# A change to a kernel

A Trainium2 kernel in raw Bass. Each change is traced through the code before it is run; then its result is given, and at the end why.

## The inputs

From the reference program:

~~~python
kernel_name = 'mk_seq_preln_d2_jaxref_r8_9f8cfd'
~~~

The reference program's inputs, by name, type and shape:

~~~text
L0_attn_x: float32 [4, 512, 256]
L0_attn_q_kernel: float32 [16, 256, 128]
L0_attn_kv_kernel: float32 [2, 8, 256, 128]
L0_attn_out_kernel: float32 [16, 128, 256]
L0_attn_q_norm_scale: float32 [128]
L0_attn_k_norm_scale: float32 [128]
L0_ffn_gate_w: float32 [16, 256]
L0_ffn_w1: float32 [16, 352, 256]
L0_ffn_w2: float32 [16, 256, 176]
L0_ffn_shared_w1: float32 [704, 256]
L0_ffn_shared_w2: float32 [256, 352]
L1_attn_Wq: float32 [256, 256]
L1_attn_Wk: float32 [256, 256]
L1_attn_Wv: float32 [256, 256]
L1_attn_Wo: float32 [256, 256]
L1_attn_bo: float32 [256]
L1_ffn_w1: float32 [1024, 256]
L1_ffn_b1: float32 [1024]
L1_ffn_w2: float32 [256, 1024]
L1_ffn_b2: float32 [256]
~~~

## The kernel

This version passes the check below. Parts that the changes do not touch are left out, as marked.

~~~python
from contextlib import ExitStack
import concourse.bass as bass
from concourse import mybir
F32 = mybir.dt.float32
F32R = mybir.dt.float32r
BF16 = mybir.dt.bfloat16
ALU = mybir.AluOpType
ACT = mybir.ActivationFunctionType
AX = mybir.AxisListType
I32 = mybir.dt.int32
P = 128
BATCHES, SEQ, D = 4, 512, 256
TT = SEQ // P
KT = D // P
NTILES = BATCHES * TT
LN_EPS = 1e-5
HEADS0, KV0, HD0 = 16, 8, 128
RMS_EPS = 1e-6
ATTN_SCALE0 = 0.08838834764831845
GROUPS = KV0
STEPS = GROUPS * TT
OLDER_STEPS = STEPS - GROUPS
K_RING, V_RING, PROB_RING, PART_RING = 2 * GROUPS, 4 * GROUPS, 4, 4
LAST_LAG = 10
CHUNKS, STAGES = GROUPS + 4, 3
EXPERTS, INTER, TOP_K, SHARED = 16, 176, 6, 352
FEATS = EXPERTS * INTER + SHARED
FT = -(-FEATS // P)
ROUTE, ROUTED = 17, 16
SHARED_TILES = SHARED // P
WEIGHTED = FT - SHARED_TILES
C_RING = 3
SG_RING = 3
PIECE = 32
HEADS1, HD1 = 16, 16
PAIRS = HEADS1 // 2
HEADS_T = P // HD1
PAIRS_T = HEADS_T // 2
VW = 32
MAX_ROW = 48
STACK_RING = 4
COPIES = ((0, 0, 1), (0, 1, 0))
STACK_ROWS, HEAD_ROWS = 3 * HD1, 64
STACKED = 2 * 16
KEPT_COPIES = 2 * 3 * 16
S1_RING = 3
SCALE1 = 0.25
RAW_USES, FIRST_USES, LAST_USES = 8, 4, 6
DFF = 1024
HT = DFF // P
H_RING = 3
QUANT_EPS = 1e-8
def build(nc, dram, out):
    with ExitStack() as ctx:
        def sem(name):
            return ctx.enter_context(nc.semaphore(name))
        def sb(name, shape, dt=F32, where=None):
            return (where or ctx).enter_context(nc.sbuf_tensor(name, shape, dt))
        ps = ctx.enter_context(nc.psum_tensor("ps", [P, 8, 512], F32))
        copies, comb_rows = dram["copies"], dram["comb_rows"]
        x_res = sb("x_res", [P, NTILES, D])
        xn = sb("xn", [P, TT, D])
        xnT = [sb(f"xnT_{part}", [P, KT, SEQ], F32R) for part in ("hi", "lo")]
        yT = sb("yT", [P, KT, SEQ])
        ident = sb("ident", [P, P])
        bn_st = sb("bn_st", [P, TT, 6])
        bn_mv = sb("bn_mv", [P, TT, 2])
        ln_ve = sb("ln_ve", [P, TT])
        ln_rs = sb("ln_rs", [P, TT])
        minus_half = sb("minus_half", [P, 16])
        eps_sum = sb("eps_sum", [P, 3])
        spare = sb("spare", [P, 2])
        part_a = ExitStack()
        wqkv = [sb(f"wqkv_{part}", [P, GROUPS, KT, 4 * P], F32R, part_a) for part in ("hi", "lo")]
        wo = [sb(f"wo0_{part}", [P, HEADS0, D], F32R, part_a) for part in ("hi", "lo")]
        ident_b = sb("ident_b", [P, P], BF16, part_a)
        idle = sb("idle", [P, 1], where=part_a)
        causal = sb("causal", [P, 2, P], BF16, part_a)
        older = sb("older", [P, 2, P], I32, part_a)
        qks = sb("qks", [P, 3, P], where=part_a)
        cos3 = sb("cos3", [P, TT, 3, P], where=part_a)
        sin3 = sb("sin3", [P, TT, 3, P], where=part_a)
        v0 = sb("v0", [P, V_RING, P], where=part_a)
        ssum = sb("ssum", [P, 2, 3], where=part_a)
        msq = sb("msq", [P, 2, 3], where=part_a)
        rms = sb("rms", [P, 2, 3], where=part_a)
        qkT = sb("qkT", [P, K_RING, 3, P], where=part_a)
        nmax = sb("nmax", [P, 2, 2], where=part_a)
        psums = sb("psums", [P, 2, 2], where=part_a)
        rsums = sb("rsums", [P, 2, 2], where=part_a)
        prob = yT[:].rearrange("p a (b h f) -> p (a b) h f", b=2, h=2)
        probT = sb("probT", [P, 2, 2, P], where=part_a)
        parted = sb("parted", [P, PART_RING, 2, 2, P], where=part_a)
# ... lines 94 to 194 left out
        scored, merged, max_ready, prob_ready = sem("scored"), sem("merged"), sem("max_ready"), sem("prob_ready")
        inv_ready = sem("inv_ready")
        normed = sem("normed")
        prob_turned, probT_ready, probT_parted = sem("prob_turned"), sem("probT_ready"), sem("probT_parted")
        attended, enc_high, enc_split = sem("attended"), sem("enc_high"), sem("enc_split")
# ... lines 200 to 224 left out
        def wait(eng, s, value):
            if not (isinstance(value, int) and value <= 0):
                eng.wait_ge(s, value)
        def alone(m):
            return m % STEPS < GROUPS
        def with_older(m):
            return m // STEPS * OLDER_STEPS + max(m % STEPS - GROUPS + 1, 0)
# ... lines 232 to 234 left out
        def slot_age(j):
            age = 1
            while sg_slot(j - age) != sg_slot(j):
                age += 1
            return age
        def owners(m):
            owner = [EXPERTS if f < SHARED else min((f - SHARED) // INTER, EXPERTS - 1) for f in range(m * P, m * P + P)]
            starts = [f for f in range(P) if f == 0 or owner[f] != owner[f - 1]]
            return [(owner[f], f, end) for f, end in zip(starts, starts[1:] + [P])]
        c_slot = lambda m: (m - SHARED_TILES) % C_RING
        def c_count(m):
            return 16 * sum(len(owners(i)) for i in range(SHARED_TILES, m + 1) if c_slot(i) == c_slot(m))
        C_COUNTS = [max(c_count(m) for m in range(SHARED_TILES, FT) if c_slot(m) == s) for s in range(C_RING)]
        def c_last(b, m):
            before = [i for i in range(SHARED_TILES, FT) if c_slot(i) == c_slot(m)]
            at = before.index(m)
            return b * WEIGHTED + before[at - 1] - SHARED_TILES + 1 if at else (b - 1) * WEIGHTED + before[-1] - SHARED_TILES + 1
        def s1_slot(p):
            return 1 if p % (2 * TT * PAIRS) == 2 * TT * PAIRS - 1 else p % (2 * TT * PAIRS) % S1_RING
        def s1_age(p):
            age = 1
            while s1_slot(p - age) != s1_slot(p):
                age += 1
            return age
        def raw_before(b):
            if isinstance(b, int) and b in (0, BATCHES):
                return -2 if b == 0 else FIRST_USES + RAW_USES * (BATCHES - 2) + LAST_USES
            return b * RAW_USES - (RAW_USES - FIRST_USES)
        MLP_AFTER = {2: (0,), 3: (1, 2, 3, 4, 5, 6, 7, 8)}
# ... lines 264 to 271 left out
            def load_chunk(j):
                if j >= STAGES + GROUPS:
                    sp.wait_ge(wo_split, j - STAGES - GROUPS + 1)
                elif j >= STAGES:
                    sp.wait_ge(wqkv_split, j - STAGES + 1)
                src = dram["wqkv"][:, j] if j < GROUPS else dram["wo0"][:, 4 * (j - GROUPS):4 * (j - GROUPS) + 4, :]
                sp.dma_start(stage[:, j % STAGES, :], src.rearrange("p c f -> p (c f)")).then_inc(chunk_loaded[j % STAGES], 16)
# ... lines 279 to 300 left out
            def keep_comb(b):
                sp.wait_ge(route_step, b * ROUTE + (3 + ROUTE))
                sp.dma_start(comb_rows[b], cT[0:EXPERTS + 1, :]).then_inc(comb_kept, 16)
                sp.wait_ge(comb_kept, 16 * (b + 1))
            def spread_rows(b, m):
                if b >= 1 or m >= SHARED_TILES + C_RING:
                    sp.wait_ge(weighted, c_last(b, m))
                for row, first, end in owners(m):
                    sp.dma_start(c_rows[first:end, c_slot(m), :],
                                 comb_rows[b, row].unsqueeze(0).to_broadcast((end - first, SEQ))
                                 ).then_inc(c_loaded[c_slot(m)], 16)
# ... lines 312 to 336 left out
            def keep_copies(b, tile):
                if b >= 1:
                    for s in range(STACK_RING):
                        sp.wait_ge(stacked[s], STACKED * (2 * (b - 1) + tile + 1))
                for which in range(2):
                    if b == 0:
                        sp.wait_ge(qk1_split, 2 * tile + which + 1)
                    else:
                        sp.wait_ge(raw_used, (raw_before(b) if tile else raw_before(b - 1) + 4) + which + 1)
                    for copy, part in enumerate(COPIES[which]):
                        sp.dma_start(copies[tile, which, :, copy * HD1:(copy + 1) * HD1, :],
                                     qk1[part][:, tile, which, :].bitcast(F32)).then_inc(copies_kept[tile], 16)
            def stack_pair(b, n):
                k = b * PAIRS + n
                if n % PAIRS_T == 0:
                    sp.wait_ge(copies_kept[n // PAIRS_T], KEPT_COPIES * (b + 1))
                if k >= STACK_RING:
                    sp.wait_ge(st_ready, (k - STACK_RING + 1) * 2 * TT)
                for which, dst in enumerate((qst, kst)):
                    h = n % PAIRS_T * 2
                    sp.dma_start(dst[:, n % STACK_RING, :].bitcast(F32),
                                 copies[n // PAIRS_T, which, h:h + 2].rearrange("h r f -> (h r) f")
                                 ).then_inc(stacked[n % STACK_RING], 16)
# ... lines 360 to 371 left out
        def _(pool):
# ... lines 373 to 377 left out
            def rstd(i):
                pool.wait_ge(ln_var, i + 1)
                nc.gpsimd.tensor_tensor(ln_rs[:], ln_ve[:], minus_half[:, 0:TT], ALU.pow).then_inc(ln_rstd, 1)
            def tile_rms(b, t):
                pool.wait_ge(tile_var, b * TT + t + 1)
                nc.gpsimd.tensor_tensor(ln_rs[:, t % TT:t % TT + 1], ln_ve[:, t % TT:t % TT + 1], minus_half[:, 0:1], ALU.pow
                                        ).then_inc(tile_rstd, 1)
            def split_wo(j):
                pool.wait_ge(chunk_high, j + 1)
                c = 4 * (j - GROUPS)
                nc.gpsimd.tensor_tensor(wo[1][:, c:c + 4, :].rearrange("p h f -> p (h f)"), stage[:, j % STAGES, :],
                                        wo[0][:, c:c + 4, :].rearrange("p h f -> p (h f)"), ALU.subtract).then_inc(wo_split, 1)
            def part_probT(b, n, new, old):
                m = n - 7
                if (new if m >= 0 else old) and not alone(m):
                    kb, s, r = b * STEPS + m, m % 2, m % PART_RING
                    pool.wait_ge(probT_ready, kb + 1)
                    if old or m >= PART_RING:
                        pool.wait_ge(attended, kb - PART_RING + 1)
                    if not isinstance(b, int):
                        nc.gpsimd.tensor_tensor(idle[:], minus_half[:, 0:1], minus_half[:, 0:1], ALU.add)
                    nc.gpsimd.affine_select(parted[:, r, 0], probT[:, s], [[0, 2], [-1, P]], ALU.is_gt, 0.0,
# ... lines 400 to 415 left out
            def tables(t):
                h2 = HD0 // 2
                three = lambda table, half: table[:, t:t + 1, half].to_broadcast((P, 3, half.stop - half.start))
                nc.gpsimd.tensor_tensor(cos3[:, t], three(cos_in, slice(0, HD0)), qks[:], ALU.mult).then_inc(tables_ready, 1)
                nc.gpsimd.tensor_tensor(sin3[:, t, :, 0:h2], three(sin_in, slice(0, h2)), qks[:, :, h2:HD0], ALU.mult
                                        ).then_inc(tables_ready, 1)
                nc.gpsimd.tensor_tensor(sin3[:, t, :, h2:HD0], three(sin_in, slice(h2, HD0)), qks[:, :, 0:h2], ALU.mult
                                        ).then_inc(tables_ready, 1)
# ... lines 424 to 443 left out
            def add_bias(b):
                xs = x_res[:, b * TT:(b + 1) * TT, :]
                nc.gpsimd.tensor_tensor(xs, xs, bo1[:].unsqueeze(1).to_broadcast((P, TT, D)), ALU.add
                                        ).then_inc(bias_added, 1)
# ... lines 448 to 457 left out
            def norm_apply(i, b):
                pool.wait_ge(xn_turned, i * KT + 1)
                pool.wait_ge(ln_rstd, i + 1)
                for t in range(TT):
                    nc.gpsimd.tensor_scalar(xn[:, t, :], x_res[:, b * TT + t, :], bn_mv[:, t, 0:1], ln_rs[:, t:t + 1],
                                            ALU.subtract, ALU.mult).then_inc(xn_ready, 1)
            def low_part(b, off, parts, high, highs):
                pool.wait_ge(raw_kept, raw_before(b) + off + 1)
                pool.wait_ge(high, highs)
                nc.gpsimd.tensor_tensor(parts[1], raw[:, off % 2, :], parts[0], ALU.subtract).then_inc(raw_used, 1)
            def low_tile(b, off, batch, tile, which):
                low_part(b, off, [x[:, tile, which, :] for x in qk1], qk1_high, batch * 4 + 2 * tile + which + 1)
            def add_out(b, off, half):
                pool.wait_ge(raw_kept, raw_before(b) + off + 1)
                xs = x_res[:, (b - 1) * TT + 2 * half:(b - 1) * TT + 2 * half + 2, :].rearrange("p t d -> p (t d)")
                nc.gpsimd.tensor_tensor(xs, raw[:, off % 2, :], xs, ALU.add).then_inc(raw_used, 1)
# ... lines 474 to 498 left out
        def _(dve):
            V = nc.vector
            def x_tile(b, t):
                return x_res[:, bass.ds(b * TT + t, 1), :].rearrange("p a d -> p (a d)")
            def norm_stats(i, b, tiles=range(TT)):
                for t in tiles:
                    V.bn_stats(bn_st[:, t, :], x_tile(b, t)).then_inc(ln_stats, 1)
                if TT - 1 in tiles:
                    dve.wait_ge(ln_stats, i * TT + TT)
                    V.memset(spare[:, 0:1], 0.0)
                    for t in range(TT):
                        V.bn_aggr(bn_mv[:, t, :], bn_st[:, t, :]).then_inc(ln_aggr, 1)
                    dve.wait_ge(ln_aggr, i * TT + TT)
                    V.tensor_scalar(ln_ve[:], bn_mv[:, :, 1], LN_EPS, None, ALU.add).then_inc(ln_var, 1)
            def norm_apply(i, b, tiles=range(TT)):
                if 0 in tiles:
                    dve.wait_ge(ln_rstd, i + 1)
                    dve.wait_ge(xn_turned, i * KT + 1)
                for t in tiles:
                    V.tensor_scalar(xn[:, t, :], x_tile(b, t), bn_mv[:, t, 0:1], ln_rs[:, t:t + 1],
                                    ALU.subtract, ALU.mult).then_inc(xn_ready, 1)
            def split_xnT(i):
                for c in range(KT):
                    dve.wait_ge(xnT_high, i * KT + c + 1)
                    V.tensor_tensor(xnT[1][:, c, :], ps[:, c, :], xnT[0][:, c, :], ALU.subtract
                                    ).then_inc(xnT_ready, 1)
            V.memset(spare[:, 0:1], 0.0).then_inc(xn_turned, 1)
            def tile_stats_of(b, t):
                i = t % TT
                V.bn_stats(bn_st[:, i, :], x_tile(b, t)).then_inc(tile_stats, 1)
                dve.wait_ge(tile_stats, b * TT + t + 1)
                V.memset(spare[:, 0:1], 0.0)
                V.bn_aggr(bn_mv[:, i, :], bn_st[:, i, :]).then_inc(tile_aggr, 1)
                dve.wait_ge(tile_aggr, b * TT + t + 1)
                V.tensor_scalar(ln_ve[:, i:i + 1], bn_mv[:, i, 1:2], LN_EPS, None, ALU.add).then_inc(tile_var, 1)
            def tile_apply(b, t):
                i = t % TT
                dve.wait_ge(tile_rstd, b * TT + t + 1)
                V.tensor_scalar(xn[:, i, :], x_tile(b, t), bn_mv[:, i, 0:1], ln_rs[:, i:i + 1],
                                ALU.subtract, ALU.mult).then_inc(tile_normed, 1)
            def tile_low(b, t):
                at = slice(t % TT * P, (t % TT + 1) * P)
                dve.wait_ge(tile_high, b * TT + t + 1)
                V.tensor_tensor(xnT[1][:, :, at], ps[:, 2, 0:D].rearrange("p (c f) -> p c f", c=KT), xnT[0][:, :, at],
                                ALU.subtract).then_inc(tile_ready, 1)
            dve.wait_ge(x_loaded[0], 16)
            tile_stats_of(0, 0)
            tile_apply(0, 0)
            tile_low(0, 0)
            def split_wqkv(g):
                dve.wait_ge(chunk_high, g + 1)
                V.tensor_tensor(wqkv[1][:, g].rearrange("p c f -> p (c f)"), stage[:, g % STAGES, :],
                                wqkv[0][:, g].rearrange("p c f -> p (c f)"), ALU.subtract).then_inc(wqkv_split, 1)
            split_wqkv(0)
            dve.wait_ge(tables_loaded, 4 * 16)
            V.tensor_scalar(qks[:, 0:2, :], qks[:, 0:2, :], ATTN_SCALE0 * HD0 ** 0.5, None, ALU.mult
                            ).then_inc(scales_ready, 1)
            V.tensor_scalar(qks[:, 2, :], qks[:, 2, :], HD0 ** 0.5, None, ALU.mult).then_inc(scales_ready, 1)
            dve.wait_ge(scales_ready, 2)
            H2 = HD0 // 2
            def turned_in(table, half):
                return table[:, 0:1, half].to_broadcast((P, 3, H2))
            V.tensor_tensor(cos3[:, 0], cos_in[:, 0:1, :].to_broadcast((P, 3, P)), qks[:], ALU.mult
                            ).then_inc(tables0_ready, 1)
            V.tensor_tensor(sin3[:, 0, :, 0:H2], turned_in(sin_in, slice(0, H2)), qks[:, :, H2:HD0], ALU.mult
                            ).then_inc(tables0_ready, 1)
            V.tensor_tensor(sin3[:, 0, :, H2:HD0], turned_in(sin_in, slice(H2, HD0)), qks[:, :, 0:H2], ALU.mult
                            ).then_inc(tables0_ready, 1)
            split_wqkv(1)
            dve.wait_ge(tables0_ready, 3)
            def attention_step(b, n, new, old, following):
                k0, t, g = b * STEPS, n // GROUPS, n % GROUPS
                valid = lambda m: new if m >= 0 else old
                m = n - 6
                if valid(m):
                    k, s = k0 + m, m % 2
                    dve.wait_ge(prob_ready, k + 1)
                    V.reciprocal(rsums[:, s, :], psums[:, s, :]).then_inc(inv_ready, 1)
                m = n - 4
                if valid(m):
                    k, s = k0 + m, m % 2
                    bank = ps[:, 3 + s, :].rearrange("p (h a f) -> p h a f", h=2, a=2)
                    dve.wait_ge(scored, k + 1)
                    if not alone(m):
                        V.memset(spare[:, 1:2], 0.0)
                        V.copy_predicated(bank[:, :, 1, :], older[:], bank[:, :, 0, :]).then_inc(merged, 1)
                m = n - 6
                if valid(m):
                    k, s = k0 + m, m % 2
                    dve.wait_ge(inv_ready, k + 1)
                    V.tensor_tensor(prob[:, m % PROB_RING], prob[:, m % PROB_RING],
                                    rsums[:, s, :].unsqueeze(2).to_broadcast((P, 2, P)), ALU.mult).then_inc(normed, 1)
                m = n - 9
                if valid(m):
                    k, s = k0 + m, m % 2
                    dve.wait_ge(enc_high, k + 1)
                    V.tensor_tensor(enc[1][:, s, :], ps[:, 6, 0:2 * P], enc[0][:, s, :], ALU.subtract
                                    ).then_inc(enc_split, 1)
                m = n - 4
                if valid(m):
                    k, s = k0 + m, m % 2
                    bank = ps[:, 3 + s, :].rearrange("p (h a f) -> p h a f", h=2, a=2)
                    if not alone(m):
                        dve.wait_ge(merged, b * OLDER_STEPS + with_older(m))
                    V.tensor_reduce(nmax[:, s, :], bank[:, :, 1, :], AX.X, ALU.max, negate=True).then_inc(max_ready, 1)
                m = n - 1
                if valid(m):
                    k, s = k0 + m, m % 2
                    dve.wait_ge(rotated, k + 1)
                    dve.wait_ge(rms_ready, k + 1)
                    if old or m >= 2:
                        dve.wait_ge(qk_turned, k - 1)
                    V.tensor_tensor(qkn[:, s, :].rearrange("p (h f) -> p h f", h=3),
                                    rope1[:, s, :].rearrange("p (h f) -> p h f", h=3),
                                    rms[:, s, :].unsqueeze(2).to_broadcast((P, 3, P)), ALU.mult
                                    ).then_inc(qk_normed, 1)
                if new:
                    k, s = k0 + n, n % 2
                    dve.wait_ge(squared, k + 1)
                    if old or n >= 2:
                        dve.wait_ge(rotated, k - 1)
                        dve.wait_ge(qk_normed, k - 1)
                    V.reduce_sum(ssum[:, s, :], sq[:, s, :].rearrange("p (h f) -> p h f", h=3), AX.X
                                 ).then_inc(summed, 1)
                    dve.wait_ge(summed, k + 1)
                    dve.wait_ge(v0_kept, k + 1)
                    if not old and g == 0 and t > 0:
                        dve.wait_ge(tables_ready, 3 * t)
                    V.tensor_tensor(rope1[:, s, :], ps[:, s, 0:3 * P], cos3[:, t, :, :].rearrange("p h f -> p (h f)"), ALU.mult)
                    rh = ps[:, s, 0:3 * P].rearrange("p (h f) -> p h f", h=3)
                    o2 = rope2[:, s, :].rearrange("p (h f) -> p h f", h=3)
                    V.tensor_tensor(o2[:, :, 0:H2], rh[:, :, H2:HD0], sin3[:, t, :, 0:H2], ALU.mult)
                    V.tensor_tensor(o2[:, :, H2:HD0], rh[:, :, 0:H2], sin3[:, t, :, H2:HD0], ALU.mult
                                    ).then_inc(roped, 1)
                if new and (following or t < TT - 1):
                    if g == 1:
                        if not old and t in (0, TT - 1):
                            dve.wait_ge(x_loaded[1 + t // (TT - 1)], 16)
                        tile_stats_of(b, t + 1)
                    if g == 3:
                        tile_apply(b, t + 1)
                    if g == 5:
                        tile_low(b, t + 1)
                m = n - 10
                if valid(m) and m % GROUPS == GROUPS - 1:
                    dve.wait_ge(heads_used, k0 + m + 1)
                    V.tensor_tensor(x_tile(b, m // GROUPS), ps[:, 7, 0:D], x_tile(b, m // GROUPS), ALU.add
                                    ).then_inc(out0_added, 1)
            dve.wait_ge(older_loaded, 16)
            for n in range(STEPS):
                if 2 <= n + 2 < GROUPS:
                    split_wqkv(n + 2)
                attention_step(0, n, True, False, True)
            with dve.Fori(1, BATCHES - 1) as b:
                for n in range(STEPS):
                    attention_step(b, n, True, True, True)
# ... lines 655 to 670 left out
            def route(b, ahead):
                links = [0 if ahead else ROUTED]
                def link(ins, wait_now=True):
                    links[0] += 1
                    ins.then_inc(route_step, 1)
                    if wait_now:
                        dve.wait_ge(route_step, b * ROUTE + (3 + links[0]))
                if not ahead:
                    dve.wait_ge(comb_turned, b + 1)
                    link(V.tensor_copy(cT, ps[0:PIECE, 7, :]))
# ... lines 681 to 701 left out
            def add_half(b, half):
                dve.wait_ge(y_turned, b * 2 + half + 1)
                for t in (2 * half, 2 * half + 1):
                    V.tensor_tensor(x_tile(b, t), ps[:, 7, (t % 2) * D:(t % 2 + 1) * D], x_tile(b, t),
                                    ALU.add).then_inc(y_added, 1)
            def expert_step(b, j, new, old, first=False):
# ... lines 708 to 714 left out
                def gated():
                    dve.wait_ge(silu_ready, b * FT + j + 1)
                    s = sg_slot(j)
                    V.tensor_tensor(sg[:, s, :], ps[:, 2 + j % 2, :], sg[:, s, :], ALU.mult).then_inc(gated_ready, 1)
                if new and j in (2, 3):
                    gated()
                m = weighted_tile(j)
                if m is not None and (new if m >= 0 else old):
                    k, s = b * FT + m, sg_slot(m)
                    if m < 0 or m >= SHARED_TILES:
# ... lines 725 to 737 left out
                if new and j == 0:
                    route(b, True)
                if new and j < FT and j not in (2, 3):
                    gated()
                if new and j == 1:
# ... lines 743 to 745 left out
            def split_moe(j):
                dve.wait_ge(moe_high, j + 1)
                V.tensor_tensor(w1moe[1][:, j], w1_in[:, j % 2], w1moe[0][:, j], ALU.subtract)
                V.tensor_tensor(w2moe[1][:, j, :], w2_in[:, j % 2, :], w2moe[0][:, j, :], ALU.subtract
                                ).then_inc(moe_split, 1)
# ... lines 751 to 759 left out
            def split_weights(count, w, w_in):
                dve.wait_ge(wc_high, count)
                V.tensor_tensor(w[1][:].rearrange("p c f -> p (c f)"), w_in[:], w[0][:].rearrange("p c f -> p (c f)"),
                                ALU.subtract).then_inc(wc_split, 1)
            def split_tile(b, tile, which, bank=0):
                dve.wait_ge(qk1_high, b * 4 + (2 * tile + which + 1))
                V.tensor_tensor(qk1[1][:, tile, which, :], ps[:, bank, :], qk1[0][:, tile, which, :], ALU.subtract
                                ).then_inc(qk1_split, 1)
# ... lines 768 to 782 left out
            def pair_step(b, n, new, old, following):
                kb, kq, i_next = b * PAIRS, b * (PAIRS // 2), b + BATCHES + 1
                valid = lambda m: new if m >= 0 else old
                for i in range(2 * TT):
# ... lines 787 to 801 left out
                    if new and n == 1 and i % 2 == 1:
                        if i == 1:
                            if not following:
                                dve.wait_ge(raw_used, raw_before(2))
                            dve.wait_ge(xn_ready, i_next * TT)
# ... lines 807 to 822 left out
            def ternary_scales():
                dve.wait_ge(wabs_summed, 1)
                V.tensor_scalar(wscl[:], ps[:, 1, 0:2], 1.0 / (DFF * D), QUANT_EPS, ALU.mult, ALU.max
                                ).then_inc(quant_step, 1)
                dve.wait_ge(quant_step, 4)
                V.tensor_scalar(whalf[:], wscl[:], 0.5, None, ALU.mult).then_inc(quant_step, 1)
                V.tensor_scalar(wmhalf[:], wscl[:], -0.5, None, ALU.mult).then_inc(quant_step, 1)
                dve.wait_ge(quant_step, 6)
            def ternary_weights(i):
                wait(dve, quantized, i)
                V.tensor_scalar(wneg[:], flat[i], wmhalf[:, i:i + 1], None, ALU.is_lt).then_inc(quant_step, 1)
                dve.wait_ge(quant_step, 7 + i)
                V.scalar_tensor_tensor(tern[i], flat[i], whalf[:, i:i + 1], wneg[:], ALU.is_gt, ALU.subtract
                                       ).then_inc(quantized, 1)
# ... lines 837 to 849 left out
            def mlp_step(b, f, new, old, following):
# ... lines 851 to 855 left out
                m = hidden_split(f)
                if m is not None and (new if m >= 0 else old):
                    k, s = b * HT + m, m % HT % H_RING
                    dve.wait_ge(h_high, k + 1)
# ... lines 860 to 876 left out
                for f in MLP_AFTER.get(n, ()):
                    mlp_step(0, f, True, False, True)
            dve.wait_ge(raw_used, raw_before(BATCHES) + 2)
            with dve.Fori(1, BATCHES - 1) as b:
                for f in range(HT + 1):
                    mlp_step(b, f, True, True, True)
            for f in range(HT + 1):
                mlp_step(BATCHES - 1, f, True, True, False)
            for f in range(4):
                mlp_step(BATCHES, f, False, True, False)
        @block.scalar
        def _(act):
            A = nc.scalar.activation
            def keep_xnT(i):
                for c in range(KT):
                    act.wait_ge(xn_turned, i * KT + c + 2)
                    A(xnT[0][:, c, :], ps[:, c, :], ACT.Copy).then_inc(xnT_high, 1)
            def tile_keep(b, t):
                at = slice(t % TT * P, (t % TT + 1) * P)
                act.wait_ge(tile_turned, b * TT + t + 1)
                A(xnT[0][:, :, at], ps[:, 2, 0:D].rearrange("p (c f) -> p c f", c=KT), ACT.Copy).then_inc(tile_high, 1)
            tile_keep(0, 0)
            def split_chunk(j):
                act.wait_ge(chunk_loaded[j % STAGES], 16 * (j // STAGES + 1))
                dst = wqkv[0][:, j].rearrange("p c f -> p (c f)") if j < GROUPS else (
                    wo[0][:, 4 * (j - GROUPS):4 * (j - GROUPS) + 4, :].rearrange("p h f -> p (h f)"))
                A(dst, stage[:, j % STAGES, :], ACT.Copy).then_inc(chunk_high, 1)
            split_chunk(0)
            split_chunk(1)
            def attention_step(b, n, new, old, following):
                k0, t, g = b * STEPS, n // GROUPS, n % GROUPS
                valid = lambda m: new if m >= 0 else old
                m = n - 7
                if valid(m):
                    k, s = k0 + m, m % 2
                    act.wait_ge(prob_turned, k + 1)
                    if old or m >= 2:
                        act.wait_ge(attended, k - 1)
                    if old or m >= 3:
                        act.wait_ge(probT_parted, b * OLDER_STEPS + with_older(m - 2))
                    A(probT[:, s], ps[:, 5, 0:2 * P].rearrange("p (h f) -> p h f", h=2), ACT.Copy).then_inc(probT_ready, 1)
                m = n - 9
                if valid(m):
                    k, s = k0 + m, m % 2
                    act.wait_ge(attended, k + 1)
                    if old or m >= 2:
                        act.wait_ge(heads_used, k - 1)
                    A(enc[0][:, s, :], ps[:, 6, 0:2 * P], ACT.Copy).then_inc(enc_high, 1)
                if new:
                    k, s = k0 + n, n % 2
                    act.wait_ge(projected, k + 1)
                    if old or n >= 2:
                        act.wait_ge(rotated, k - 1)
                    A(sq[:, s, :], ps[:, s, 0:3 * P], ACT.Square).then_inc(squared, 1)
                    if old:
                        act.wait_ge(attended, k - V_RING + GROUPS + 1)
                    A(v0[:, n % V_RING, :], ps[:, s, 3 * P:4 * P], ACT.Copy).then_inc(v0_kept, 1)
                m = n - 2
                if valid(m):
                    k = k0 + m
                    act.wait_ge(qk_turned, k + 1)
                    A(qkT[:, m % K_RING, :, :], ps[:, 2, 0:3 * P].rearrange("p (h f) -> p h f", h=3), ACT.Copy
                      ).then_inc(qkT_ready, 1)
                if new and (following or t < TT - 1) and g == 5:
                    tile_keep(b, t + 1)
                m = n - 4
                if valid(m):
                    k, s = k0 + m, m % 2
                    act.wait_ge(max_ready, k + 1)
                    if not old and m == 0:
                        act.wait_ge(tables_ready, 3 * (TT - 1))
                    if old or m >= 2:
                        act.wait_ge(inv_ready, k - 1)
                    if old or m >= PROB_RING:
                        act.wait_ge(prob_turned, k - PROB_RING + 1)
                    for h in range(2):
                        ins = A(prob[:, m % PROB_RING, h, :], ps[:, 3 + s, (2 * h + 1) * P:(2 * h + 2) * P], ACT.Exp,
                                bias=nmax[:, s, h:h + 1], accum_out=psums[:, s, h:h + 1])
                    ins.then_inc(prob_ready, 1)
            for n in range(STEPS):
                if n + 2 < CHUNKS:
                    split_chunk(n + 2)
                attention_step(0, n, True, False, True)
            with act.Fori(1, BATCHES - 1) as b:
                for n in range(STEPS):
                    attention_step(b, n, True, True, True)
            for n in range(STEPS):
                attention_step(BATCHES - 1, n, True, True, False)
            for n in range(LAST_LAG):
                attention_step(BATCHES, n, False, True, False)
                if n == 1:
                    keep_xnT(0)
            def split_moe(j):
                act.wait_ge(moe_loaded[j % 2], 32 * (j // 2 + 1))
                A(w1moe[0][:, j], w1_in[:, j % 2], ACT.Copy)
                A(w2moe[0][:, j, :], w2_in[:, j % 2, :], ACT.Copy).then_inc(moe_high, 1)
            def expert_step(b, j, new, old, first=False):
                if first and j + 2 < FT:
                    split_moe(j + 2)
                if new and j in (2, 3):
                    silu(b, j, old)
                m = weighted_tile(j)
                if m is not None and (new if m >= 0 else old):
                    k = b * FT + m
                    if m < 0 or m >= SHARED_TILES:
                        act.wait_ge(weighted, (b if m >= 0 else b - 1) * WEIGHTED + m % FT - SHARED_TILES + 1)
                    else:
                        act.wait_ge(gated_ready, k + 1)
                    age = 1 if m == 0 else 3 if m == 1 else 2
                    if old or m >= 2:
                        act.wait_ge(y_used, k - age + 1)
                    A(moe_act[0][:, m % FT % 2, :], sg[:, sg_slot(m), :], ACT.Copy).then_inc(act_high, 1)
                if new and j == FT:
                    keep_xnT(b + 1)
                if new and j == 0:
                    act.wait_ge(route_step, b * ROUTE + 3 + 2)
                    A(gexp, lg[:], ACT.Exp).then_inc(gate_exp, 1)
                if new and j < FT and j not in (2, 3):
                    silu(b, j, old)
                if old and j == 1:
                    act.wait_ge(y_used, b * FT)
                    for c in range(KT):
                        A(yT[:, c, :], ps[:, 4 + c, :], ACT.Copy).then_inc(yT_ready, 1)
            def silu(b, j, old):
                k, age = b * FT + j, slot_age(j)
                act.wait_ge(gu_ready, k + 1)
                if old or j >= age:
                    act.wait_ge(act_ready, k - age + 1)
                A(sg[:, sg_slot(j), :], ps[:, j % 2, :], ACT.Silu).then_inc(silu_ready, 1)
            act.wait_ge(gate_loaded, 16)
            A(gate[0][:], gate_in, ACT.Copy).then_inc(gate_high, 1)
            split_moe(0)
            split_moe(1)
# ... lines 1010 to 1014 left out
            def split_weights(loaded, w, w_in):
                act.wait_ge(loaded, 16)
                A(w[0][:].rearrange("p c f -> p (c f)"), w_in[:], ACT.Copy).then_inc(wc_high, 1)
            def split_tile(b, tile, which, bank=0, old=True):
                if old and which == 0:
                    act.wait_ge(copies_kept[tile], KEPT_COPIES * b)
                act.wait_ge(qk1_ready, b * 4 + (2 * tile + which + 1))
                A(qk1[0][:, tile, which, :], ps[:, bank, :], ACT.Copy).then_inc(qk1_high, 1)
            def keep_values(b, half, old, bank=0):
                if old and half == 0:
                    act.wait_ge(o1_ready, b * (PAIRS // 2))
                act.wait_ge(v_ready, 2 * b + half + 1)
                A(v1[:, 2 * half:2 * half + 2, :].rearrange("p t (h c) -> p t h c", h=HEADS1)[:, :, :, 0:HD1],
                  ps[:, bank, :].rearrange("p (t h c) -> p t h c", t=2, h=HEADS1), ACT.Copy).then_inc(v_kept, 1)
            for j in range(FT + 1):
                expert_step(BATCHES - 1, j, True, True)
# ... lines 1031 to 1043 left out
            def keep_raw(b, off):
                wait(act, raw_used, raw_before(b) + off - 1)
                A(raw[:, off % 2, :], ps[:, 0, :], ACT.Copy).then_inc(raw_kept, 1)
            def pair_step(b, n, new, old, following):
                kb, kq = b * PAIRS, b * (PAIRS // 2)
                valid = lambda m: new if m >= 0 else old
                for i in range(2 * TT):
# ... lines 1051 to 1064 left out
                    if old and (n, i) in (((3, 2), (3, 4)) if new else ((3, 0), (3, 2))):
                        c = i // 2 - 1 if new else i // 2
                        act.wait_ge(on_turned, KT * b - 1 + c)
                        A(oTn[:, c, :], ps[:, 0, :], ACT.Copy).then_inc(oTn_ready, 1)
                    if new and (n, i) in ((3, 6), (4, 0)):
                        j, c = b + BATCHES + 1, n - 3
                        act.wait_ge(xn_turned, j * KT + c + 2)
                        A(xnT[0][:, c, :], ps[:, 0, :], ACT.Copy).then_inc(xnT_high, 1)
                        keep_raw(b, 2 + c)
                    if following and (n, i) in ((4, 5), (5, 3)):
                        split_tile(b + 1, 0, n - 4)
                        keep_raw(b, n)
                    if old and (n, i) in (((6, 5), (7, 3)) if new else ((3, 4), (3, 6))):
                        half = n - 6 if new else i // 2 - 2
                        act.wait_ge(out1_ready, 2 * b - 1 + half)
                        keep_raw(b, half if not new else 6 + half if following else 4 + half)
                    if n % 2 == 0 and i == 4 and valid((n - 4) // 2):
                        u = (n - 4) // 2
                        act.wait_ge(o1_ready, kq + u + 1)
                        if old or u >= 2:
                            act.wait_ge(o1_turned, kq + u - 1)
                        A(oT1[:, u % 2, :], ps[:, 6, :], ACT.Copy).then_inc(oT1_kept, 1)
            act.wait_ge(c_rest_loaded, 2 * 16)
            for n in range(PAIRS):
# ... lines 1089 to 1095 left out
            def mlp_step(b, f, new, old, following):
                if new and f < HT:
# ... lines 1098 to 1103 left out
                    if old or f >= age:
                        act.wait_ge(h_used, k - age + 1)
                    A(hact2[0][:, s, :], hact[:, s, :], ACT.Copy).then_inc(h_high, 1)
                if following and f == HT:
                    keep_xnT(b + 2 * BATCHES + 1)
# ... lines 1109 to 1123 left out
        def _(pe):
            MM, T = nc.tensor.matmul, nc.tensor.transpose
            def split_product(out, left, right, first, last):
                MM(out, left[0], right[1], start=first, stop=False)
                MM(out, left[1], right[0], start=False, stop=False)
                return MM(out, left[0], right[0], start=False, stop=last)
            def turn_xn(i):
                pe.wait_ge(xn_ready, i * TT + TT)
                for c in range(KT):
                    for t in range(TT):
                        ins = T(ps[:, c, t * P:(t + 1) * P], xn[:, t, c * P:(c + 1) * P], ident[:])
                    ins.then_inc(xn_turned, 1)
            pe.wait_ge(consts_loaded, 16)
            pe.wait_ge(masks_loaded, 32)
            def turn_tile(b, t):
                i = t % TT
                pe.wait_ge(tile_normed, b * TT + t + 1)
                for c in range(KT):
                    ins = T(ps[:, 2, c * P:(c + 1) * P], xn[:, i, c * P:(c + 1) * P], ident[:])
                ins.then_inc(tile_turned, 1)
            turn_tile(0, 0)
            def attention_step(b, n, new, old, following):
                k0 = b * STEPS
                valid = lambda m: new if m >= 0 else old
                m = n - 9
                if valid(m):
                    k, r = k0 + m, m % PART_RING
                    if alone(m):
                        pe.wait_ge(probT_ready, k + 1)
# ... lines 1153 to 1165 left out
                if new:
                    k, t, g, s = k0 + n, n // GROUPS, n % GROUPS, n % 2
                    if g == 0:
                        pe.wait_ge(tile_ready, b * TT + t + 1)
                    if not old and t == 0:
                        pe.wait_ge(wqkv_split, g + 1)
                    if old or n >= 2:
# ... lines 1173 to 1179 left out
                if valid(m):
                    k = k0 + m
                    pe.wait_ge(qk_normed, k + 1)
                    if old or m >= 1:
# ... lines 1184 to 1190 left out
                if valid(m):
                    k, s = k0 + m, m % 2
                    pe.wait_ge(qkT_ready, k + 1)
                    if old or m >= 2:
# ... lines 1195 to 1198 left out
                    for h in range(2):
                        for part in ((1,) if alone(m) else (0, 1)):
                            ins = MM(bank[:, h, part, :], qkT[:, m % K_RING, h, :],
                                     qkT[:, (m if part else m - GROUPS) % K_RING, 2, :],
                                     start=not alone(m) and h == 0 and part == 0,
                                     stop=h == 1 and part == 1, skip_group_check=True)
                    ins.then_inc(scored, 1)
                if new and (following or n // GROUPS < TT - 1) and n % GROUPS == 5:
                    pe.wait_ge(qkT_ready, k0 + n - 1)
                    turn_tile(b, n // GROUPS + 1)
                m = n - 10
                if valid(m):
                    k, s, g = k0 + m, m % 2, m % GROUPS
                    pe.wait_ge(enc_split, k + 1)
                    if not old and m < GROUPS and g % 2 == 0:
                        pe.wait_ge(wo_split, g // 2 + 1)
                    if g == 0 and (old or m >= GROUPS):
# ... lines 1216 to 1221 left out
                if valid(m):
                    k = k0 + m
                    pe.wait_ge(normed, k + 1)
                    if old or m >= 1:
                        pe.wait_ge(probT_ready, k)
                    for h in range(2):
                        ins = T(ps[:, 5, h * P:(h + 1) * P], prob[:, m % PROB_RING, h, :], ident[:])
                    ins.then_inc(prob_turned, 1)
            for n in range(STEPS):
# ... lines 1231 to 1243 left out
            def turn_half(b, half):
                for t in (2 * half, 2 * half + 1):
                    for c in range(KT):
                        ins = T(ps[:, 7, (t % 2) * D + c * P:(t % 2) * D + (c + 1) * P],
                                yT[:, c, t * P:(t + 1) * P], ident[:])
                ins.then_inc(y_turned, 1)
            def expert_step(b, j, new, old, first=False):
                k = b * FT + j
                def down(m):
                    pe.wait_ge(act_ready, b * FT + m + 1)
                    if old and m == 0:
                        pe.wait_ge(yT_ready, b * KT)
                    for c in range(KT):
                        ins = split_product(ps[:, 4 + c, :], [w[:, m % FT, c * P:(c + 1) * P] for w in w2moe],
                                            [a[:, m % FT % 2, :] for a in moe_act], m % FT == 0, m % FT == FT - 1)
                    ins.then_inc(y_used, 1)
                my = summed_tile(j)
                if new and j == FT:
                    pe.wait_ge(gated_ready, b * FT + FT)
                    turn_xn(b + 1)
                if my is not None and j in (0, FT) and (new if my >= 0 else old):
                    down(my)
                if new and j == 0:
# ... lines 1267 to 1288 left out
                if new and j == 2:
                    pe.wait_ge(route_step, b * ROUTE + (3 + ROUTE))
                if my is not None and 0 < j < FT and (new if my >= 0 else old):
                    down(my)
                if old and j == 2:
# ... lines 1294 to 1306 left out
            def project_tile(b, tile, which, bank=0):
                at = which * D + tile * P
                for c in range(KT):
                    ins = split_product(ps[:, bank, :], [w[:, c, at:at + P] for w in wqk1],
                                        [x[:, c, :] for x in xnT], c == 0, c == KT - 1)
                ins.then_inc(qk1_ready, 1)
            def project_values(b, half, bank=0):
                for t in (2 * half, 2 * half + 1):
                    for c in range(KT):
                        ins = split_product(ps[:, bank, t % 2 * D:(t % 2 + 1) * D], [x[:, c, t * P:(t + 1) * P] for x in xnT],
                                            [w[:, c, :] for w in wv1], c == 0, c == KT - 1)
                ins.then_inc(v_ready, 1)
            def turn_chunk(i, c):
                if c == 0:
                    pe.wait_ge(xn_ready, i * TT + TT)
                for t in range(TT):
                    ins = T(ps[:, 0, t * P:(t + 1) * P], xn[:, t, c * P:(c + 1) * P], ident[:])
                ins.then_inc(xn_turned, 1)
            def turn_out(b, c):
                for t in range(TT):
                    ins = T(ps[:, 0, t * P:(t + 1) * P], otok[:, t, c * P:(c + 1) * P], ident[:])
                ins.then_inc(on_turned, 1)
            def project_out(b, half):
                for t in (2 * half, 2 * half + 1):
                    for c in range(KT):
                        ins = MM(ps[:, 0, (t % 2) * D:(t % 2 + 1) * D],
                                 oTn[:, c, t * P:(t + 1) * P], wo1[:, c, :], start=c == 0, stop=c == KT - 1)
                ins.then_inc(out1_ready, 1)
            def pair_step(b, n, new, old, following):
                kb, kq, i_next, before = b * PAIRS, b * (PAIRS // 2), b + BATCHES + 1, raw_before(b)
                valid = lambda m: new if m >= 0 else old
                for i in range(2 * TT):
# ... lines 1339 to 1437 left out
                    if old and (n, i) == ((7, 3) if new else (3, 6)):
                        pe.wait_ge(raw_kept, before + (1 if not new else 7 if following else 5))
                        project_out(b - 1, 1)
            pe.wait_ge(xnT_ready, BATCHES * KT + KT)
# ... lines 1442 to 1462 left out
            def mlp_step(b, f, new, old, following):
                def down(m):
                    pe.wait_ge(h_split, b * HT + m + 1)
                    if old and m == 0:
                        pe.wait_ge(yT_ready, (b + BATCHES) * KT)
                    for c in range(KT):
                        for part in (1, 0):
                            ins = MM(ps[:, 4 + c, :], wt2[:, m % HT, c * P:(c + 1) * P],
                                     hact2[part][:, m % HT % H_RING, :], start=m % HT == 0 and part == 1,
                                     stop=m % HT == HT - 1 and part == 0)
                    ins.then_inc(h_used, 1)
                m = hidden_used(f)
                if following and f == HT:
                    if not old:
                        pe.wait_ge(raw_kept, raw_before(BATCHES) + 2)
                    turn_xn(b + 2 * BATCHES + 1)
                if f in (0, HT) and (new if m >= 0 else old):
                    down(m)
                if new and f < HT:
                    k = b * HT + f
                    if f == 0 and not old:
                        pe.wait_ge(raw_used, raw_before(BATCHES - 1) + 4)
                    elif f == 0:
# ... lines 1486 to 1492 left out
                    ins.then_inc(h_ready, 1)
                if new and m is not None and 0 < f < HT:
                    down(m)
                if old and f in (2, 3):
# ... lines 1497 to 1520 left out
def kernel(**inputs):
# ... lines 1522 to 1524 left out
    def tiles(a, k):
        return np.ascontiguousarray(a.reshape(k, P, -1).transpose(1, 0, 2))
# ... lines 1527 to 1570 left out
    for name, a in arrays.items():
        a = np.ascontiguousarray(a)
        feeds[f"in_{name}"] = a
        dram[name] = nc.dram_tensor(f"in_{name}", a.shape, mybir.dt.from_np(a.dtype), kind="ExternalInput").ap()
    dram["copies"] = nc.dram_tensor("copies", (2, 2, HEADS_T, HEAD_ROWS, SEQ), F32, kind="Internal").ap()
    dram["comb_rows"] = nc.dram_tensor("comb_rows", (BATCHES, EXPERTS + 1, SEQ), F32, kind="Internal").ap()
    out = nc.dram_tensor("out_x", (BATCHES, SEQ, D), F32, kind="ExternalOutput").ap()
# ... lines 1578 to 1581 left out
~~~

## The check

Each version is built for the chip and then run in the instruction-level simulator with its race detector on. The run must end, and the outputs must be finite and agree with the reference within bounds. A version can fail by a data race, a semaphore race, a deadlock, NaN or inf, wrong values, a read of memory that it has not written, or a refusal by the build. The simulator fills memory that was never written with NaN and refuses most reads of bytes that still belong to an earlier tile. The race detector takes semaphore waits and drains, with what follows from them, as order. Queue order serves between TensorE's matmuls and transposes, except in the row-tile case below; on another engine it does not order a compute instruction's write after an earlier compute instruction's read, whatever the distance. It also counts as data races, when nothing orders them, two engines on one PSUM bank and 32-partition quadrant, reads included; two matmuls from different row tiles of one tiling mode into one bank and quadrant; and two Pool instructions in which different Q7 cores both read or both write the same 16 partitions, the cores being counted from each operand's start partition. A wait on an engine's compute instruction covers its earlier compute instructions. Most reads of SBUF or PSUM bytes last written under another tensor's name are refused, padding included.

## Change 1, to the kernel above

~~~diff
--- before.py
+++ after.py
@@ -22,6 +22,7 @@
 OLDER_STEPS = STEPS - GROUPS
 K_RING, V_RING, PROB_RING, PART_RING = 2 * GROUPS, 4 * GROUPS, 4, 4
 LAST_LAG = 10
+FILL_STEPS = 2 * GROUPS
 CHUNKS, STAGES = GROUPS + 4, 3
 EXPERTS, INTER, TOP_K, SHARED = 16, 176, 6, 352
 FEATS = EXPERTS * INTER + SHARED
@@ -583,9 +584,11 @@
                         V.memset(spare[:, 1:2], 0.0)
                         V.copy_predicated(bank[:, :, 1, :], older[:], bank[:, :, 0, :]).then_inc(merged, 1)
                 m = n - 6
-                if valid(m):
+                if valid(m) and (old or m >= FILL_STEPS):
                     k, s = k0 + m, m % 2
                     dve.wait_ge(inv_ready, k + 1)
+                    if not old and m == FILL_STEPS:
+                        dve.wait_ge(normed, FILL_STEPS)
                     V.tensor_tensor(prob[:, m % PROB_RING], prob[:, m % PROB_RING],
                                     rsums[:, s, :].unsqueeze(2).to_broadcast((P, 2, P)), ALU.mult).then_inc(normed, 1)
                 m = n - 9
@@ -939,6 +942,13 @@
                       ).then_inc(qkT_ready, 1)
                 if new and (following or t < TT - 1) and g == 5:
                     tile_keep(b, t + 1)
+                m = n - 6
+                if valid(m) and not old and m < FILL_STEPS:
+                    k, s, r = k0 + m, m % 2, m % PROB_RING
+                    act.wait_ge(inv_ready, k + 1)
+                    for h in range(2):
+                        ins = A(prob[:, r, h, :], prob[:, r, h, :], ACT.Copy, scale=rsums[:, s, h:h + 1])
+                    ins.then_inc(normed, 1)
                 m = n - 4
                 if valid(m):
                     k, s = k0 + m, m % 2
~~~

### Trace

1. The hunks in order.
 - Constant: `FILL_STEPS = 2 * GROUPS` = 16.
 - DVE attention_step: the in-place `prob` multiply at m = n-6, with its `inv_ready` wait and `normed` increment, is skipped for m = 0..15 of batch 0. At m = 16 there is a new `dve.wait_ge(normed, FILL_STEPS)`.
 - ACT attention_step: for those sixteen m, two Copy activations scale `prob[:, r, h, :]` by `rsums[:, s, h:h + 1]`, after `tile_keep` and before the Exp of m = n-4. The second increments `normed`. No PSUM bank is touched.

2. Coverage. In batch 0, n = 6 gives m = 0 on ACT and n = 21 gives m = 15; n = 22 gives m = 16 on DVE, up to m = 25 at n = 31. In batch 1, n = 0 gives m = -6 with `old` true, so DVE runs and `not old` keeps ACT out. Each step is normalized exactly once and the total of `normed` is unchanged.

3. Operands. Input and output are fp32 SBUF, [128, 128]. The scale is a [128, 1] fp32 pointer, which the Trainium skill's ScalarE page allows beside an immediate. Copy computes scale times input in fp32, the same product as before. Per head, slot and column match the Exp's `psums[:, s, h:h + 1]` and DVE's reciprocal of it.

4. Does ACT read finished `prob` and `rsums`? Queue order alone is not taken. Exp of m increments `prob_ready`, and the increment on h = 1 covers h = 0. DVE waits `prob_ready, k + 1`, runs the reciprocal, and increments `inv_ready`. ACT waits `inv_ready, k + 1`. At m = 0 that is value 1, at m = 9 value 10, at m = 15 value 16. Both RAW edges and the in-place write are covered.

5. Can DVE overwrite `rsums` while ACT reads it? Slot s is next written by the reciprocal of m+2 at step m+8, after `prob_ready` reaches m+3. That count comes from ACT's Exp of m+2 at step m+6, which follows the scaling of m there. For m = 14 the writer is m = 16, waiting for 17. A wait on an engine's compute instruction covers its earlier compute instructions, so the reader is done. From m = 16 on, the old DVE path remains: `normed` to PE's transpose at m+6, then `projected`, `squared`, and DVE's wait at step m+7, ahead of the reciprocal at m+8.

6. Could the ring slot be reused too soon? Exp of m+4 waits `prob_turned, k - PROB_RING + 1`; PE's transpose waits `normed, k + 1` first. Four slots, m = 4 waits for 1 and m = 19 waits for 16. Closed. The alias with `yT` is no new question: the first Exp's waits on `max_ready` and `tables_ready` precede every scaling.

7. Is `normed` met by different increments? ACT supplies 1..16 in its queue. DVE's first increment, at m = 16, sits behind `wait_ge(normed, 16)`. A PE wait for 16 is therefore met only by ACT's last, and one for 17 only by DVE's first.

8. Does PE lose ordering that DVE's `normed` carried? It used to cover DVE through step n-1 and the `copy_predicated` of step n. ACT's increment now carries DVE through the reciprocal of step n, which still includes step n-1. The lost part is mainly the `copy_predicated` of m = n-4; its bank is next written for m = n-2. Before that scoring, PE's guard under `if old or m >= 2` is left out; that same guard must already serve m = 2, scored before much `normed` traffic. `merged` precedes `max_ready` and `prob_ready` for non-alone steps. DVE's `nmax` rewrite also keeps the reciprocal's `prob_ready` wait.

9. Is there a cycle? At step n ACT waits for the reciprocal of n-6, which on DVE stands before `max_ready` of n-4, and ACT's next instruction, Exp, already waited for the latter. Only Exp is behind the scaling within the step. PE's `normed` wait ends its step; before the scaling, ACT needs `projected`, `qk_turned`, `attended` and `tile_turned`, with `turn_tile` printed ahead of PE's `normed` wait. At n = 22, DVE waits for ACT's scaling of m = 15 at step 21, which needs `inv_ready` 16 from DVE's own step 21. Pool's order is partly left out, but the scaling adds no wait on Pool. No cycle shows.

10. Weighing. No fault is found. The riskiest new access is ACT's read of `rsums` against DVE's reciprocal two steps later, closed by `dve.wait_ge(prob_ready, k + 1)` because the scaling sits before the Exp; the shared count is closed by `dve.wait_ge(normed, FILL_STEPS)`. The forecast is a pass, with the left-out PE guards as the remaining doubt.

Verdict before the run: it passes the check (chance of passing: 88 in 100).

### Result

The version passed the check. It also gave the right result on a Trainium2 chip.

## Why change 1 passed

A near version failed with a semaphore race:

~~~text
SemaphoreRace: DVE (I-2380) increments semaphore 167:normed from 16 to 17 and is not ordered after PE (I-10837)'s wait for it >= 16, which can be met by Activation (I-6908) (incremented it to 16) and also by this update: on hardware the wait may pass after either.
~~~

From that version to this one:

~~~diff
--- before.py
+++ after.py
@@ -588,4 +588,6 @@
                     k, s = k0 + m, m % 2
                     dve.wait_ge(inv_ready, k + 1)
+                    if not old and m == FILL_STEPS:
+                        dve.wait_ge(normed, FILL_STEPS)
                     V.tensor_tensor(prob[:, m % PROB_RING], prob[:, m % PROB_RING],
                                     rsums[:, s, :].unsqueeze(2).to_broadcast((P, 2, P)), ALU.mult).then_inc(normed, 1)
~~~

The fragile place is the handover of `normed`. In batch 0 ACT increments it for m = 0..15, to 16; DVE takes m = 16 at n = 22.

Without the added wait, nothing printed puts DVE's increment behind ACT's last. Before that multiply DVE waits for `prob_ready` 17, which comes from ACT's Exp of m = 16 at n = 20, and for `inv_ready` 17, its own. ACT scales m = 15 only at n = 21, after that step's Square.

PE waits for `normed` >= 16 before it transposes `prob` of m = 15. The near version's message names this: PE's wait can be met by Activation (I-6908), which made it 16, and also by DVE (I-2380). If DVE's came first, the count could reach 16 with ACT's scaling unfinished.

`dve.wait_ge(normed, FILL_STEPS)` puts all sixteen ACT increments before DVE's first. Both versions share the other changed lines, so this wait alone removes the race. The deciding rule, for increments and a `>=` wait like the one in the message: an increment that could also meet the wait must be ordered after it or after the increments that the wait counted; here it is ordered after ACT's increments.

The data edges hold too: `act.wait_ge(inv_ready, k + 1)` covers `prob` and `rsums`, and the reciprocal of m + 2 waits on an Exp queued behind the scaling of m. The run on the chip gave the right result.

The trace in hindsight. The forecast was right. Step 7 decided it: ACT supplies 1..16 and DVE's first increment stands behind a wait for 16. Step 5 supports it, with the reciprocal of m = 16 waiting for `prob_ready` 17.

Step 8 rested on PE's left-out guard before scoring; its inference from m = 2 is weak, since m = 2 is an `alone` step without `copy_predicated`. Step 5's chain from m = 16 on used the left-out offset of PE's transpose, and step 9 left Pool's order open. The pass settles these for the checker: no data race on the score banks or `rsums`, and no deadlock.

To carry over. When the early increments of one semaphore move to another engine, check at the handover that the new owner's first increment waits for the old owner's last, since data waits such as `prob_ready` and `inv_ready` may stop one step short of it.
